# A change to a kernel

A Trainium2 kernel in raw Bass. Each change is traced through the code before it is run; then its result is given, and at the end why.

## The inputs

From the reference program:

~~~python
kernel_name = 'mk_conv_seq_d4_conv_nchw64_r4_9de1a8'
~~~

The reference program's inputs, by name, type and shape:

~~~text
x: float32 [8, 16, 64, 64]
L0_conv_ln_w: float32 [16]
L0_conv_ln_b: float32 [16]
L0_conv_w01: float32 [16, 1, 1, 7]
L0_conv_b01: float32 [16]
L0_conv_w11: float32 [16, 1, 1, 11]
L0_conv_b11: float32 [16]
L0_conv_w21: float32 [16, 1, 1, 21]
L0_conv_b21: float32 [16]
L0_conv_w02: float32 [16, 1, 7, 1]
L0_conv_b02: float32 [16]
L0_conv_w12: float32 [16, 1, 11, 1]
L0_conv_b12: float32 [16]
L0_conv_w22: float32 [16, 1, 21, 1]
L0_conv_b22: float32 [16]
L0_conv_proj_w: float32 [16, 16]
L0_conv_proj_b: float32 [16]
L1_conv_gauss_kernel: float32 [9, 9]
L1_conv_w1: float32 [16, 32]
L1_conv_b1: float32 [32]
L1_conv_w2: float32 [32, 1]
L1_conv_b2: float32 [1]
L2_conv_shift1: float32 [1, 16, 1, 1]
L2_conv_shift2: float32 [1, 16, 1, 1]
L2_conv_weight: float32 [16, 16, 3, 3]
L2_conv_w1: float32 [1, 16, 1, 1]
L2_conv_gamma: float32 [16]
L2_conv_beta: float32 [16]
L2_conv_running_mean: float32 [16]
L2_conv_running_var: float32 [16]
L3_conv_gauss_kernel: float32 [9, 9]
L3_conv_w1: float32 [16, 32]
L3_conv_b1: float32 [32]
L3_conv_w2: float32 [32, 1]
L3_conv_b2: float32 [1]
~~~

## The kernel

This version passes the check below. Parts that the changes do not touch are left out, as marked.

~~~python
from contextlib import ExitStack
import numpy as np
import concourse.bass as bass
from concourse import mybir
F32 = mybir.dt.float32
F32R = mybir.dt.float32r
ALU = mybir.AluOpType
ACT = mybir.ActivationFunctionType
P = 128
B, C, H, W = 8, 16, 64, 64
HEADS = 8
CP = C // HEADS
PIX = H * W
BANK = 512
ROWS = BANK // W
CHUNKS = PIX // BANK
PXT = PIX // P
KW = (21, 11, 7)
CENTRE = KW[0] // 2
BAND = H + W - 1
KG = 9
R = KG // 2
BLK = 8
PADDED = H + 2 * R
CB = W // BLK
RB = H // BLK
QC = 2 * BLK
HIDDEN = 32
HALF = B // 2
OFF_BAND = -1e34
TAPS = 9
LN_EPS = 1e-5
L2_EPS_SQ = 1e-24
NORM_EPS = 1e-5
VECS = ["ln_w", "ln_b", "proj_b", "shift1", "shift2", "gamma", "beta", "mean", "var", "w1",
        "g1_b1", "g1_b2", "g3_b1", "g3_b2"]
VEC = {name: i for i, name in enumerate(VECS)}
def spread(ap, shape):
    return ap.broadcast_to(list(shape))
def build(nc, d, band, out):
    keep = ExitStack()
    with keep:
        def sb(stack, name, shape):
            return stack.enter_context(nc.sbuf_tensor(name, shape, F32))
        def sem(name):
            return keep.enter_context(nc.semaphore(name))
        ident = sb(keep, "ident", [P, P])
        vec = sb(keep, "vec", [P, len(VECS)])
        pad_a = sb(keep, "pad_a", [P, PADDED, PADDED])
        ps = keep.enter_context(nc.psum_tensor("ps", [P, 8, BANK], F32))
# ... lines 51 to 56 left out
        with ExitStack() as l0:
# ... lines 58 to 67 left out
            with ExitStack() as ln:
                l0_norm(nc, sem, lambda n, s: sb(ln, n, s), d, ident, vec, pad_a, ps, x0,
                        xrow, xcol, toep, onehot, beta, projblk, const_in, later, band, x_again)
            o1c = sb(l0, "o1c", [P, HEADS, B, W])
            o2r = sb(l0, "o2r", [P, HEADS, B, H])
            with ExitStack() as cv:
                l0_conv(nc, sem, lambda n, s: sb(cv, n, s), ident, onehot, ps, xrow, xcol, toep, projblk,
                        beta, o1c, o2r, rn)
            attn_c = sb(l0, "attn_c", [P, B, HEADS, W])
            attn_r = sb(l0, "attn_r", [P, B, HEADS, H])
            with ExitStack() as hd:
                after = l0_out(sem, lambda n, s: sb(hd, n, s), vec, ps, x0, x_again, attn_c, attn_r,
                               later["outblk"], pad_a,
                               [t[:].rearrange("p n b h -> p (n b h)").rearrange("p (q a l) -> p q a l", q=2, l=32)
                                for t in (xrow, xcol)])
                l0_attention(nc, sem, lambda n, s: sb(hd, n, s), ident, ps,
                             xrow, o1c, xcol, o2r, rn, attn_c, attn_r, after)
        pad_b = sb(keep, "pad_b", [P, PADDED, PADDED])
        norm = sb(keep, "norm", [P, 2])
        wb = keep.enter_context(nc.sbuf_tensor("wb", [P, TAPS, P], F32R))
        with ExitStack() as g:
            negative = sb(g, "negative", [P, TAPS * P])
            raw, raw_in = later["c_weight"]
            wb_ready = sem("wb_ready")
            blur(nc, sem, lambda n, s: sb(g, "g1_" + n, s), "g1", later, ident, vec, ps, pad_a, norm, pad_b, None,
                 beside=lambda dve: binary_weights(dve, raw, negative, wb, raw_in, wb_ready))
        with ExitStack() as c:
            binconv(nc, sem, lambda n, s: sb(c, n, s),
                    lambda n, s: c.enter_context(nc.sbuf_tensor(n, s, F32R)), vec, ps, wb, norm, pad_a, pad_b)
        with ExitStack() as g:
            blur(nc, sem, lambda n, s: sb(g, "g3_" + n, s), "g3", later, ident, vec, ps, pad_b, norm, None, out)
def turned_view(lay):
    return lay[:].rearrange("p n b h -> p (n b h)").rearrange("p (m i) -> p m i", i=32)
def l0_norm(nc, sem, sb, d, ident, vec, pad_a, ps, x0, xrow, xcol, toep, onehot, beta,
# ... lines 102 to 143 left out
    CONSTS = 8
    with nc.Block() as block:
# ... lines 146 to 167 left out
        def _(pool):
            pool.memset(pad_a[:], 0.0).then_inc(zeroed, 1)
            pool.wait_ge(windows_in, 16 * 4)
            pool.wait_ge(const_in, 16 * CONSTS)
            pool.tensor_tensor(toep[:, 0].rearrange("p c (k w) -> p c k w", k=2),
                               spread(windows[:, 0, :, ::-1].unsqueeze(2), [P, C, 2, W]),
                               spread(mask[:, 0].unsqueeze(1).unsqueeze(3), [P, C, 2, W]), ALU.mult)\
                .then_inc(toep_ready, 1)
            pool.tensor_tensor(toep[:, 1].rearrange("p c (h k) -> p c h k", k=2),
                               spread(windows[:, 1, :, ::-1].unsqueeze(3), [P, C, H, 2]),
                               spread(mask[:, 1].unsqueeze(1).unsqueeze(1), [P, C, H, 2]), ALU.mult)\
                .then_inc(toep_ready, 1)
        @block.tensor
        def _(pe):
# ... lines 182 to 197 left out
            for a in range(2):
                pe.wait_ge(xc_copied, 1 + a)
                pe.wait_ge(var_out[a], 1)
                for c in range(4):
                    tr = pe.transpose(ps[:, a, P * c:P * c + P], var_row[:, BANK * a + P * c:BANK * a + P * c + P],
                                      ident[:])
                tr.then_inc(var_turned, 1)
            pe.wait_ge(bias_read, 1)
            for t in range(PXT):
                if t % 4 == 0:
                    for cp in range(CP):
                        pe.wait_ge(rstd_wide[cp], t // 4 + 1)
                tr = pe.transpose(ps[:, t // 4, P * (t % 4):P * (t % 4) + P],
                                  wide[:, t].rearrange("p c b n -> p (c b n)"), ident[:])
                if t % 4 == 3:
                    tr.then_inc(rstd_spread, 1)
            for base, lines in ((0, sq[:].rearrange("p (i m) -> p i m", m=P)),
                                (CHUNKS, sq[:].rearrange("p (m i) -> p i m", m=P))):
                for g in range(CHUNKS):
# ... lines 217 to 220 left out
                    for i in range(4):
                        tr = pe.transpose(ps[:, g, P * i:P * i + P], lines[:, 4 * g + i], ident[:])
                    tr.then_inc(turned, 1)
        def turned_out(lay, g):
            return turned_view(lay)[:, :, 4 * g:4 * g + 4].rearrange("p m i -> p i m")
        def turned_in(g):
            return ps[:, g, :].rearrange("p (i m) -> p i m", m=P)
        def widen(copy, j, cp):
            tiles = slice(4 * j, 4 * j + 4)
            copy(wide[:, tiles, cp], spread(rstd[:, tiles, :].unsqueeze(3), [P, 4, B, HEADS]))\
                .then_inc(rstd_wide[cp], 1)
        @block.scalar
        def _(act):
            act.dma_start(taps[:], d["taps"]).then_inc(taps_in, 16)
            for t, name in ((meansel, "meansel"), (ident, "ident"), (vec, "vec"), (bias_lhs, "bias_lhs"),
                            (bias_rhs, "bias_rhs"), (onehot, "onehot"), (mask, "mask"), (projblk, "projblk")):
                act.dma_start(t[:], d[name]).then_inc(const_in, 16)
# ... lines 238 to 290 left out
def l0_conv(nc, sem, sb, ident, onehot, ps, xrow, xcol, toep, projblk, beta, o1c, o2r, rn):
# ... lines 292 to 298 left out
    def channels(t, n):
        return turned_view(lay[t]).rearrange("p (c b n) i -> p n c b i", c=CP, b=B)[:, n]
# ... lines 301 to 317 left out
    JOBS = 2 * CHUNKS
    TENSORS = ((xrow, 1, 0, 0), (o1c, 2, 0, 1), (xcol, 3, 1, 0), (o2r, 0, 1, 1))
    SUM_BANK, NORM_BANK = 6, 7
    STRIP = 16
    ON_POOL = (2, 5, 7)
    def lines(t, inner, strip, side):
        across, along = slice(STRIP * strip, STRIP * strip + STRIP), slice(32 * side, 32 * side + 32)
        if inner == 0:
            return img[t][:, across, along]
        return img[t][:, along, across].rearrange("p h (w o) -> p w h o", o=2)
    def wait_evacuated(eng, j, on_v, on_s):
        eng.wait_ge(on_v, j // 2 + 1)
        if j > 0:
            eng.wait_ge(on_s, (j + 1) // 2)
    with nc.Block() as block:
        @block.tensor
        def _(pe):
# ... lines 335 to 342 left out
            for j in range(JOBS):
# ... lines 344 to 350 left out
                for i in range(4):
                    mm = pe.transpose(ps[:, j % 4, P * i:P * i + P], turned_view(lay[t])[:, :, 4 * g + i], ident[:])
                mm.then_inc(turn_mm, 1)
            def norm_sums(i, half):
                heads = range(4 * half, 4 * half + 4)
                pe.wait_ge(squared_p, len(ON_POOL) * i + sum(m <= heads[-1] for m in ON_POOL))
                pe.wait_ge(squared_s, (HEADS - len(ON_POOL)) * i + sum(m not in ON_POOL for m in range(heads[-1] + 1)))
                for m in heads:
                    q = 32 * (m % 4)
                    mm = pe.matmul(ps[q:q + 32, SUM_BANK, :], onehot[:, 2 * TENSORS[i][1] + half, :], sqs[:, m, :],
                                   start=(i == 0 and half == 0), stop=(i == 3 and half == 1))
                mm.then_inc(summed, 1)
# ... lines 363 to 385 left out
            for k in range(4):
                tr = pe.transpose(ps[:, NORM_BANK, P * k:P * k + P], sums[:, P * k:P * k + P], ident[:])
            tr.then_inc(nsq_mm, 1)
        @block.gpsimd
        def _(pool):
            for i in range(len(TENSORS)):
                pool.wait_ge(proj_out, CHUNKS * (i + 1))
                for m in ON_POOL:
                    if i > 0:
                        pool.wait_ge(summed, 2 * (i - 1) + m // 4 + 1)
                    src = TENSORS[i][0][:, m].rearrange("p b h -> p (b h)")
                    pool.tensor_tensor(sqs[:, m, :], src, src, ALU.mult).then_inc(squared_p, 1)
# ... lines 398 to 414 left out
            def act_square(i, m):
                act.wait_ge(proj_out, CHUNKS * (i + 1))
                if i > 0:
                    act.wait_ge(summed, 2 * (i - 1) + m // 4 + 1)
                act.activation(sqs[:, m, :], TENSORS[i][0][:, m].rearrange("p b h -> p (b h)"),
                               ACT.Square).then_inc(squared_s, 1)
# ... lines 421 to 457 left out
def l0_attention(nc, sem, sb, ident, ps, o1r, o1c, o2c, o2r, rn, attn_c, attn_r, after):
# ... lines 459 to 465 left out
    V = H + 1
# ... lines 467 to 479 left out
    QUAD = [(64 * cp, 64 * cp + 64) for cp in range(CP)]
    NORM, SCORE, OUT = (0, 1), (2, 3), ((4, 5), (6, 7))
    def wait_apart(eng, semaphore, value):
        eng.wait_ge(semaphore, value)
        eng.nop(nofuse=True)
    def is0(m):
        return isinstance(m, int) and m == 0
    def head(lay, m):
        return lay[:, bass.ds(m, 1)].rearrange("p o b h -> p (o b h)")
    def flat(t):
        return t[:].rearrange("p b h -> p (b h)")
    def spread_norms(pe, m, s, pair):
        if pair == 0:
            pe.wait_ge(rn_head, m + 1)
        for t in (2 * pair, 2 * pair + 1):
            if not (is0(m) and pair == 0):
                pe.wait_ge(unit, 4 * m + t - 1)
            for k in range(4):
                tr = pe.transpose(ps[:, NORM[t % 2], P * k:P * k + P],
                                  spread(rnh[s][:, 4 * t + k:4 * t + k + 1], [P, P]), ident[:])
            tr.then_inc(rn_spread, 1)
    def scores(pe, m, s):
        for t, (q, k) in enumerate(((q1[s], k1), (q2[s], k2))):
            pe.wait_ge(unit, 4 * m + 2 * t + 2)
            for b in range(B):
                for lo, hi in QUAD:
                    mm = pe.matmul(ps[lo:hi, SCORE[t], 64 * b:64 * b + 64], k[:, b, :], q[:, b, :],
                                   start=True, stop=True)
            mm.then_inc(score_mm, 1)
    def outputs(pe, m, s, t):
        wait_apart(pe, exped, 2 * m + t + 1)
        wait_apart(pe, v_head, 2 * m + t + 1)
        if not is0(m):
            wait_apart(pe, attn_out, 2 * m + t - 1)
        for first in range(2):
            for b0 in range(B // 2):
                for i, (b, bank) in enumerate(((b0, OUT[t][0]), (b0 + 4, OUT[t][1]))):
                    lo, hi = QUAD[first ^ i]
                    mm = pe.matmul(ps[lo:hi, bank, V * b0:V * b0 + V], e[t][lo:hi, b, :],
                                   v[s][t][lo:hi, b, :], start=True, stop=True)
        mm.then_inc(av_mm, 1)
    def pe_head(pe, m, s, more):
        scores(pe, m, s)
        for t in range(2):
            if more:
                spread_norms(pe, m + 1, 1 - s, t)
            outputs(pe, m, s, t)
    def values(act, m, s):
        for t, src in enumerate((o1c, o2r)):
            if not (isinstance(m, int) and m < 2):
                act.wait_ge(av_mm, 2 * (m - 2) + t + 1)
            act.copy(v[s][t][:, :, 0:H], head(src, m).rearrange("p (b h) -> p b h", b=B)).then_inc(v_head, 1)
    def act_head(act, m, s, more):
        for t in range(2):
            act.wait_ge(score_mm, 2 * m + t + 1)
            act.activation(flat(e[t]), ps[:, SCORE[t], :], ACT.Exp).then_inc(exped, 1)
        if more:
            values(act, m + 1, 1 - s)
    def normalise(dve, m, s, pair):
        dst = ((q1[s], k1), (q2[s], k2))[pair]
        src = ((o2r, o1r), (o1c, o2c))[pair]
        if not (isinstance(m, int) and m < 2):
            dve.wait_ge(attn_out, 2 * (m - 2) + 2)
        for i in range(2):
            t = 2 * pair + i
            dve.wait_ge(rn_spread, 4 * m + t + 1)
            dve.tensor_tensor(flat(dst[i]), head(src[i], m), ps[:, NORM[i], :], ALU.mult).then_inc(unit, 1)
    def finish(dve, m, s, t):
        sums = ps[:, OUT[t][0]:OUT[t][1] + 1, 0:HALF * V].rearrange("p k (b c) -> p k b c", c=V)
        dve.wait_ge(av_mm, 2 * m + t + 1)
        if not is0(m):
            dve.wait_ge(averaged, 2 * m + t - 1)
        dve.reciprocal(rz[t][:].rearrange("p (k b) -> p k b", k=2), sums[:, :, :, H]).then_inc(rz_ready, 1)
        dve.wait_ge(rz_ready, 2 * m + t + 1)
        if not is0(m):
            dve.wait_ge(attn_out, 2 * m + t - 1)
        dve.tensor_tensor(mean[t][:].rearrange("p (k b) h -> p k b h", k=2), sums[:, :, :, 0:H],
                          spread(rz[t][:].rearrange("p (k b) -> p k b", k=2).unsqueeze(3), [P, 2, HALF, H]),
                          ALU.mult).then_inc(averaged, 1)
        dve.wait_ge(averaged, 2 * m + t + 1)
        dst = (attn_c, attn_r)[t][:, :, bass.ds(m, 1), :].rearrange("p b o h -> p b (o h)")
        dve.tensor_tensor(dst, mean[t][:], (q2, q1)[t][s][:], ALU.add).then_inc(attn_out, 1)
    def dve_head(dve, m, s, more):
        for t in range(2):
            if more:
                normalise(dve, m + 1, 1 - s, t)
            finish(dve, m, s, t)
    def norms(pool, m, s):
        if not (isinstance(m, int) and m < 2):
            pool.wait_ge(rn_spread, 4 * (m - 1))
        pool.tensor_copy(rnh[s][:], rn[:, bass.ds(16 * m, 16)]).then_inc(rn_head, 1)
    def pool_head(pool, m, s, more):
        if more:
            norms(pool, m + 1, 1 - s)
    def heads_of(eng, head_steps):
        for m in range(2):
            head_steps(eng, m, m, True)
        with eng.Fori(0, 2) as i:
            for p in range(2):
                head_steps(eng, 2 * i + 2 + p, p, True)
        for m in range(HEADS - 2, HEADS):
            head_steps(eng, m, m % 2, m + 1 < HEADS)
    def wait_attention(eng, t):
        eng.wait_ge(unit, 4 * HEADS)
        eng.wait_ge(attn_out, 2 * HEADS - 1 + t)
    out_tensor, out_scalar, out_vector = after
    with nc.Block() as block:
        @block.tensor
        def _(pe):
            for pair in range(2):
                spread_norms(pe, 0, 0, pair)
            pe.wait_ge(ones_set, 2 * 2)
            heads_of(pe, pe_head)
            out_tensor(pe, wait_attention)
        @block.scalar
        def _(act):
            values(act, 0, 0)
            heads_of(act, act_head)
            out_scalar(act, wait_attention)
        @block.vector
        def _(dve):
            for pair in range(2):
                normalise(dve, 0, 0, pair)
            heads_of(dve, dve_head)
            out_vector(dve, wait_attention)
        @block.gpsimd
        def _(pool):
            norms(pool, 0, 0)
            for s in range(2):
                for t in range(2):
                    pool.memset(v[s][t][:, :, H:V], 1.0).then_inc(ones_set, 1)
            heads_of(pool, pool_head)
def l0_out(sem, sb, vec, ps, x0, x_again, attn_c, attn_r, out_weights, pad, turned):
    bias2 = sb("bias2", [P, 1])
    cols_turned = sem("o_cols_turned")
    rows_turned = sem("o_rows_turned")
    projected = sem("o_projected")
    added = sem("o_added")
    bias2_ready = sem("o_bias2")
    outblk, outblk_in = out_weights
    turned_c, turned_r = turned
    columns = attn_c[:].rearrange("p (q b) n w -> p q w (b n)", q=2)
    rows = attn_r[:].rearrange("p (q b) n h -> p q h (b n)", q=2)
    HALF_H, HALF_W, STRIP = H // 2, W // 2, 16
    def corner(g):
        strip, right = divmod(g, 2)
        return STRIP * strip, HALF_W * right, strip // 2, right
    def on_tensor(pe, wait_attention):
        def project(g):
            top, left, low, right = corner(g)
            first = top - HALF_H * low
            for q in range(2):
                pe.matmul(ps[64 * q:64 * q + 64, g, :], outblk[:, low, :],
                          turned_c[:, q, left:left + HALF_W, first:first + STRIP].rearrange("p w h -> p h w"),
                          start=True, stop=False)
            for q in range(2):
                mm = pe.matmul(ps[64 * q:64 * q + 64, g, :], outblk[:, right, :],
                               turned_r[:, q, top:top + STRIP, :], start=False, stop=True)
            mm.then_inc(projected, 1)
        pe.wait_ge(outblk_in, 16)
        pe.wait_ge(cols_turned, 2 * 4)
        for g in range(CHUNKS):
            if g % 2 == 0:
                pe.wait_ge(rows_turned, 2 * (g // 2) + 2)
            project(g)
    def on_scalar(act, wait_attention):
        wait_attention(act, 0)
    def on_vector(dve, wait_attention):
        pb = vec[:, VEC["proj_b"]:VEC["proj_b"] + 1]
        dve.tensor_tensor(bias2[:], pb, pb, ALU.add).then_inc(bias2_ready, 1)
        dve.wait_ge(bias2_ready, 1)
        wait_attention(dve, 1)
        for j in range(4):
            for q in range(2):
                part = slice(STRIP * j, STRIP * j + STRIP)
                dve.transpose(turned_c[:, q, part], columns[:, q, part]).then_inc(cols_turned, 1)
        def add(g):
            top, left, low, right = corner(g)
            dve.wait_ge(projected, g + 1)
            dve.scalar_tensor_tensor(
                out=pad[:, R + top:R + top + STRIP, R + left:R + left + HALF_W],
                in0=ps[:, g, :].rearrange("p (h w) -> p h w", w=HALF_W), scalar=bias2[:, 0:1],
                in1=x0[:].rearrange("p (h w) -> p h w", w=W)[:, top:top + STRIP, left:left + HALF_W],
                op0=ALU.add, op1=ALU.add).then_inc(added, 1)
        dve.wait_ge(x_again, 16)
        for j in range(4):
            for q in range(2):
                part = slice(STRIP * j, STRIP * j + STRIP)
                dve.transpose(turned_r[:, q, part], rows[:, q, part]).then_inc(rows_turned, 1)
            if j > 0:
                add(2 * j - 2)
                add(2 * j - 1)
        add(CHUNKS - 2)
        add(CHUNKS - 1)
    return on_tensor, on_scalar, on_vector
def blur(nc, sem_, sb, tag, later, ident, vec, ps, pad, norm, to_clear, out, beside=None):
    def sem(name):
        return sem_(f"{tag}_{name}")
    names = (tag + "_w1", tag + "_w2", tag + "_gband", "gmask")
    w1, w2, gband_in, gmask = (later[name][0] for name in names)
    arrived = [later[name][1] for name in names]
    gband = sb("exponents", [P, 2, BLK * BLK])
    tile = [sb(f"tile{s}", [P, CB, BLK, QC]) for s in range(2)]
    xt = [sb(f"xt{s}", [P, CB, B, 2 * C]) for s in range(2)]
    hid = sb("hid", [P, 2, CB, BLK, BLK])
    relu = sb("relu", [P, P])
    ks_sq = sb("ks_sq", [P, P])
    one = sb("one", [P, 1])
    srow = [sb(f"srow{s}", [P, P]) for s in range(2)]
    scl = [sb(f"scl{s}", [P, 4, B]) for s in range(2)]
    wgt = [[sb(f"wgt{s}{k}", [P, 2, 2, CB, BLK * BLK]) for k in range(HALF)] for s in range(2)]
    num = [sb(f"num{s}", [P, BANK]) for s in range(2)]
    rz = sb("rzb", [P, 4, HALF])
    mix = sb("mix", [P, 4, B, C])
    stats = sb("stats", [P, RB, 6])
    mv = sb("mv", [P, 2])
    std = sb("stdb", [P, 2])
    shift = sb("shift", [P, 1])
    result = sb("result", [P, PIX]) if out is not None else None
    s_dram = nc.dram_tensor(f"{tag}_s_rows", (RB, B, BANK), F32, kind="Internal").ap()
    BY_DVE, BY_POOL = (0, 1, 4, 5), (2, 3, 6, 7)
    s_wide = [[sb(f"s_wide{s}{j}", [P, CB, BLK * BLK]) for j in range(len(BY_POOL))] for s in range(2)]
    const_ready = sem("const_ready")
    band_ready = sem("band_ready")
    staged = sem("staged")
    staged_a = sem("staged_a")
    xt_mm = sem("xt_mm")
    xt_out = sem("xt_out")
    hid_mm = sem("hid_mm")
    hid_out = sem("hid_out")
    ks_mm = sem("ks_mm")
    ks_squared = sem("ks_squared")
    ks_turned = sem("ks_turned")
    small = sem("small")
    s_stored = sem("s_stored")
    s_in = [[sem(f"s_in{s}{i}") for i in range(2)] for s in range(2)]
    scl_spread = sem("scl_spread")
    logit = sem("logit")
    logit_p = sem("logit_p")
    weight = sem("weight")
    blurred = sem("blurred")
    num_out = sem("num_out")
    num_turned = sem("num_turned")
    rz_ready = sem("rz_ready")
    mixed = sem("mixed")
    low_mm = sem("low_mm")
    enhanced = sem("enhanced")
    stat = sem("stat")
    tail = sem("tail")
    rooted = sem("rooted")
    finished = [sem(f"finished{k}") for k in range(2)]
    stored = sem("stored")
    O_BANK, NT_BANK, XT_BANK, MLP_BANK = 4, 5, 6, 7
    def is0(r):
        return r == 0
    def image(r, v):
        return v if r == 0 else BY_DVE[v]
    def nth(r, v):
        return v if r == 0 else B + len(BY_DVE) * (r - 1) + v
    def weights_of(s, b):
        return wgt[s][b // 2][:, b % 2]
    def pe_hidden(pe, r):
        if r == 1 or r == 2:
            pe.wait_ge(xt_out, r)
        elif r > 2:
            pe.wait_ge(xt_out, r - 1)
            pe.wait_ge(small, 3 * r)
        rows = slice(BLK * r + R, BLK * r + R + BLK)
        for i, bank in enumerate((MLP_BANK, XT_BANK)):
            mm = pe.matmul(ps[:, bank, :], w1[:, i, :], pad[:, rows, R:R + W], start=True, stop=True)
        mm.then_inc(hid_mm, 1)
    def pe_ks(pe, r):
        pe.wait_ge(hid_out, r + 1)
        for i in range(2):
            for k in range(4):
                px = hid[:, i, 2 * k:2 * k + 2].rearrange("p t r c -> p (t r c)")
                mm = pe.matmul(ps[32 * k:32 * k + 32, MLP_BANK, 0:P], w2[:, i, :], px,
                               start=(i == 0), stop=(i == 1))
        mm.then_inc(ks_mm, 1)
    def pe_ks_turn(pe, r, s):
        pe.wait_ge(small, 3 * r + 2)
        pe.transpose(ps[:, MLP_BANK, P:2 * P], srow[s][:], ident[:]).then_inc(ks_turned, 1)
    def pe_xt(pe, g, s):
        pe.wait_ge(staged, g + 1)
        if g >= 2:
            pe.wait_ge(staged_a, g - 1)
        pe.wait_ge(small, 3 * g + 3 if g < 2 else min(3 * g + 6, 3 * RB))
        for cb in range(CB):
            bank = (XT_BANK, MLP_BANK)[cb // 4]
            tr = pe.transpose(ps[:, bank, P * (cb % 4):P * (cb % 4) + P],
                              tile[s][:, cb].rearrange("p r c -> p (r c)"), ident[:])
        tr.then_inc(xt_mm, 1)
    def pe_spread(pe, r, s, v):
        if v == 0:
            pe.wait_ge(small, 3 * r + 3)
        if nth(r, v) >= 4:
            pe.wait_ge(logit, nth(r, v) - 3)
        b = image(r, v)
        for k in range(4):
            tr = pe.transpose(ps[:, nth(r, v) % 4, P * k:P * k + P], spread(scl[s][:, k, b:b + 1], [P, P]), ident[:])
        tr.then_inc(scl_spread, 1)
    def pe_blur(pe, r, s, i, part):
        if part == 0:
            pe.wait_ge(weight, 4 * r + 2 * i + 2)
            pe.wait_ge(xt_out, r + 2)
            if not (is0(r) and i == 0):
                pe.wait_ge(num_out, 2 * r + i)
        for cb in range(4 * part, 4 * part + 4):
            for t in range(2):
                for j in range(HALF):
                    b = HALF * i + j
                    mm = pe.matmul(ps[32 * j:32 * j + 32, O_BANK, 64 * cb:64 * cb + 64],
                                   xt[(s + t) % 2][:, cb, b, :], weights_of(s, b)[:, t, cb, :],
                                   start=(t == 0), stop=(t == 1))
        if part == 1:
            mm.then_inc(blurred, 1)
    def pe_turn(pe, r, i):
        pe.wait_ge(num_out, 2 * r + i + 1)
        if i == 1:
            pe.wait_ge(mixed, 2 * r + 1)
        elif not is0(r):
            pe.wait_ge(enhanced, r)
        for k in range(4):
            tr = pe.transpose(ps[:, NT_BANK, P * k:P * k + P], num[i][:, P * k:P * k + P], ident[:])
        tr.then_inc(num_turned, 1)
    def pe_low(pe, r):
        pe.wait_ge(mixed, 2 * r + 2)
        for k in range(4):
            px = mix[:, k].rearrange("p b c -> p (b c)")
            tr = pe.transpose(ps[:, NT_BANK, P * k:P * k + P], px, ident[:])
        tr.then_inc(low_mm, 1)
    def pe_first_row(pe):
        pe_spread(pe, 0, 0, 4)
        pe_spread(pe, 0, 0, 5)
        pe_ks_turn(pe, 1, 1)
        pe_spread(pe, 0, 0, 6)
        pe_spread(pe, 0, 0, 7)
        pe_xt(pe, 1, 1)
        pe_hidden(pe, 2)
        pe_ks(pe, 2)
        pe_spread(pe, 1, 1, 0)
        pe_spread(pe, 1, 1, 1)
        pe_ks_turn(pe, 2, 0)
        pe_blur(pe, 0, 0, 0, 0)
        pe_spread(pe, 1, 1, 2)
        pe_hidden(pe, 3)
        pe_blur(pe, 0, 0, 0, 1)
        pe_spread(pe, 1, 1, 3)
        pe_ks(pe, 3)
    def pe_row(pe, r, s):
        pe_blur(pe, r - 1, 1 - s, 1, 0)
        pe_turn(pe, r - 1, 0)
        if r + 2 < RB:
            pe_ks_turn(pe, r + 2, s)
        pe_blur(pe, r - 1, 1 - s, 1, 1)
        if r + 1 < RB:
            pe_spread(pe, r + 1, 1 - s, 0)
            pe_spread(pe, r + 1, 1 - s, 1)
        if r < RB:
            pe_xt(pe, r + 1, 1 - s)
        pe_turn(pe, r - 1, 1)
        if r < RB:
            pe_blur(pe, r, s, 0, 0)
        if r + 1 < RB:
            pe_spread(pe, r + 1, 1 - s, 2)
        if r + 3 < RB:
            pe_hidden(pe, r + 3)
        if r < RB:
            pe_blur(pe, r, s, 0, 1)
        pe_low(pe, r - 1)
        if r + 1 < RB:
            pe_spread(pe, r + 1, 1 - s, 3)
        if r + 3 < RB:
            pe_ks(pe, r + 3)
    def act_hidden(act, r):
        act.wait_ge(hid_mm, r + 1)
        if not is0(r):
            act.wait_ge(ks_mm, r)
        for i, bank in enumerate((MLP_BANK, XT_BANK)):
            ins = act.activation(hid[:, i].rearrange("p k r c -> p r k c"),
                                 ps[:, bank, :].rearrange("p (r k c) -> p r k c", r=BLK, k=CB), ACT.Relu,
                                 bias=vec[:, VEC[tag + "_b1"]:VEC[tag + "_b1"] + 1], scale=1.0)
        ins.then_inc(hid_out, 1)
    def act_square(act, r):
        act.wait_ge(small, 3 * r + 1)
        act.activation(ks_sq[:], relu[:], ACT.Square, bias=one[:, 0:1], scale=20.0).then_inc(ks_squared, 1)
    def act_xt(act, g, s):
        act.wait_ge(xt_mm, g + 1)
        if not (g < 2):
            act.wait_ge(blurred, 2 * (g - 1))
        act.copy(xt[s][:, :, :, 0:C], ps[:, XT_BANK:MLP_BANK + 1, :].rearrange("p h (k b m) -> p (h k) b m", k=4, b=B))\
            .then_inc(xt_out, 1)
    def act_weight(act, r, s, pair):
        on_dve = [v for v in range(B if r == 0 else len(BY_DVE)) if image(r, v) // 2 == pair]
        on_pool = [j for j, b in enumerate(BY_POOL) if r > 0 and b // 2 == pair]
        if on_dve:
            act.wait_ge(logit, nth(r, on_dve[-1]) + 1)
        if on_pool:
            act.wait_ge(logit_p, len(BY_POOL) * (r - 1) + on_pool[-1] + 1)
        w = wgt[s][pair][:].rearrange("p b t k m -> p (b t k m)")
        act.activation(w, w, ACT.Exp).then_inc(weight, 1)
    def act_stage(act, g, s):
        act.wait_ge(xt_mm, g - 1)
        act.copy(*half_tile(g, s, 1)).then_inc(staged_a, 1)
    def act_first_row(act):
        act_weight(act, 0, 0, 0)
        act_square(act, 1)
        act_weight(act, 0, 0, 1)
        act_xt(act, 1, 1)
        act_stage(act, 2, 0)
        act_hidden(act, 2)
        act_square(act, 2)
        act_weight(act, 0, 0, 2)
        act_hidden(act, 3)
        act_weight(act, 0, 0, 3)
    def act_row(act, r, s):
        if r + 2 < RB:
            act_square(act, r + 2)
        act_weight(act, r, s, 1)
        act_weight(act, r, s, 0)
        act_xt(act, r + 1, 1 - s)
        if r + 2 <= RB:
            act_stage(act, r + 2, s)
        act_weight(act, r, s, 3)
        if r + 3 < RB:
            act_hidden(act, r + 3)
        act_weight(act, r, s, 2)
    def dve_relu(dve, r):
        dve.wait_ge(ks_mm, r + 1)
        if not is0(r):
            dve.wait_ge(ks_squared, r)
        dve.tensor_scalar(relu[:], ps[:, MLP_BANK, 0:P], vec[:, VEC[tag + "_b2"]:VEC[tag + "_b2"] + 1],
                          0.0, ALU.add, ALU.max).then_inc(small, 1)
    def dve_inverse(dve, r, s):
        dve.wait_ge(ks_squared, r + 1)
        if not (r < 3):
            dve.wait_ge(s_stored, 64 * (r - 2))
        dve.reciprocal(srow[s][:], ks_sq[:]).then_inc(small, 1)
    def dve_scale(dve, r, s):
        dve.wait_ge(ks_turned, r + 1)
        ks = ps[:, MLP_BANK, P:2 * P].rearrange("p (k m) -> p k m", k=4)[:, :, 0:B]
        dve.tensor_copy(scl[s][:], ks).then_inc(small, 1)
    def dve_logit(dve, r, s, v):
        dve.wait_ge(scl_spread, nth(r, v) + 1)
        b = image(r, v)
        if not (r < 2):
            dve.wait_ge(blurred, 2 * r + b // 4 - 3)
        shape = [P, 2, CB, BLK * BLK]
        s_in_ps = ps[:, nth(r, v) % 4, :].rearrange("p (k m) -> p k m", k=CB).unsqueeze(1)
        dve.tensor_tensor(weights_of(s, b), spread(gband[:].unsqueeze(2), shape), spread(s_in_ps, shape),
                          ALU.mult).then_inc(logit, 1)
    def dve_num(dve, r, i):
        dve.wait_ge(blurred, 2 * r + i + 1)
        if not is0(r):
            dve.wait_ge(num_turned, 2 * r + i - 1)
        dve.tensor_copy(num[i][:], ps[:, O_BANK, :]).then_inc(num_out, 1)
    def dve_mix(dve, r, i):
        nt = ps[:, NT_BANK, :].rearrange("p (k b m) -> p k b m", k=4, b=HALF)
        dve.wait_ge(num_turned, 2 * r + i + 1)
        dve.reciprocal(rz[:], nt[:, :, :, C]).then_inc(rz_ready, 1)
        dve.wait_ge(rz_ready, 2 * r + i + 1)
        if i == 0 and not is0(r):
            dve.wait_ge(low_mm, r)
        dve.tensor_tensor(mix[:, :, HALF * i:HALF * i + HALF, :], nt[:, :, :, 0:C],
                          spread(rz[:].unsqueeze(3), [P, 4, HALF, C]), ALU.mult).then_inc(mixed, 1)
    def dve_enhance(dve, r):
        dve.wait_ge(low_mm, r + 1)
        rows = pad[:, slice(BLK * r + R, BLK * r + R + BLK), R:R + W].rearrange("p r (k c) -> p r k c", c=BLK)
        low = ps[:, NT_BANK, :].rearrange("p (k r c) -> p r k c", k=CB, r=BLK)
        dve.tensor_tensor(rows, rows, low, ALU.add).then_inc(enhanced, 1)
    def dve_stats(dve, r):
        dve.wait_ge(enhanced, r + 1)
        dve.bn_stats(stats[:, r, :],
                     pad[:, slice(BLK * r + R, BLK * r + R + BLK), R:R + W]).then_inc(stat, 1)
    def dve_first_row(dve):
        dve_logit(dve, 0, 0, 0)
        dve_logit(dve, 0, 0, 1)
        dve_relu(dve, 1)
        dve_logit(dve, 0, 0, 2)
        dve_inverse(dve, 1, 1)
        dve_logit(dve, 0, 0, 3)
        dve_scale(dve, 1, 1)
        dve_logit(dve, 0, 0, 4)
        dve_relu(dve, 2)
        dve_logit(dve, 0, 0, 5)
        dve_inverse(dve, 2, 0)
        dve_logit(dve, 0, 0, 6)
        dve_scale(dve, 2, 0)
        dve_logit(dve, 0, 0, 7)
        dve_num(dve, 0, 0)
    def dve_row(dve, r, s):
        if r + 2 < RB:
            dve_relu(dve, r + 2)
        if r < RB:
            dve_logit(dve, r, s, 0)
        if r + 2 < RB:
            dve_inverse(dve, r + 2, s)
        if r < RB:
            dve_logit(dve, r, s, 1)
        if r + 2 < RB:
            dve_scale(dve, r + 2, s)
        dve_mix(dve, r - 1, 0)
        dve_num(dve, r - 1, 1)
        if r < RB:
            dve_logit(dve, r, s, 2)
            dve_logit(dve, r, s, 3)
        dve_mix(dve, r - 1, 1)
        if r < RB:
            dve_num(dve, r, 0)
        dve_enhance(dve, r - 1)
        dve_stats(dve, r - 1)
    def half_tile(g, s, odd):
        cols = pad[:, BLK * g:BLK * g + BLK, BLK * odd:BLK * odd + W]
        return (tile[s][:].rearrange("p (k o) r c -> p o k r c", o=2)[:, odd],
                cols.rearrange("p r (k c) -> p k r c", c=QC))
    def pool_stage(pool, g, s):
        if g >= 2:
            pool.wait_ge(xt_mm, g - 1)
        else:
            pool.tensor_copy(*half_tile(g, s, 1))
        pool.tensor_copy(*half_tile(g, s, 0)).then_inc(staged, 1)
    def pool_logit(pool, r, s, j):
        b = BY_POOL[j]
        if j % 2 == 0:
            pool.wait_ge(s_in[s][j // 2], 16 * min(2, len(BY_POOL) - j) * ((r + s) // 2))
        if not (r < 2):
            pool.wait_ge(blurred, 2 * r + b // 4 - 3)
        shape = [P, 2, CB, BLK * BLK]
        pool.tensor_tensor(weights_of(s, b), spread(gband[:].unsqueeze(2), shape),
                           spread(s_wide[s][j][:].unsqueeze(1), shape), ALU.mult).then_inc(logit_p, 1)
    def pool_row(pool, r, s):
        for j in range(len(BY_POOL)):
            pool_logit(pool, r, s, j)
        if r + 2 <= RB:
            pool_stage(pool, r + 2, s)
    def quarter(j):
        return (pad[:, R + 16 * j:R + 16 * j + 16, R:R + W],
                result[:, j * PIX // 4:(j + 1) * PIX // 4].rearrange("p (h w) -> p h w", w=W))
    with nc.Block() as block:
        @block.sync
        def _(sp):
            for r in range(1, RB):
                sp.wait_ge(small, 3 * r + 2)
                for k in range(4):
                    sp.dma_start(s_dram[r, :, P * k:P * k + P], srow[r % 2][32 * k:32 * k + B, :]).then_inc(s_stored, 16)
                sp.wait_ge(s_stored, 64 * r)
                for j, b in enumerate(BY_POOL):
                    if r >= 3:
                        sp.wait_ge(logit_p, len(BY_POOL) * (r - 3) + j + 1)
                    row = bass.AP(tensor=s_dram.tensor, offset=(r * B + b) * BANK, ap=[[0, P], [1, BANK]])
                    sp.dma_start(s_wide[r % 2][j][:].rearrange("p k m -> p (k m)"), row).then_inc(s_in[r % 2][j // 2], 16)
            if out is not None:
                for j in range(4):
                    sp.wait_ge(finished[j % 2], j // 2 + 1)
                    cols = slice(j * PIX // 4, (j + 1) * PIX // 4)
                    sp.dma_start(out[:, cols], result[:, cols]).then_inc(stored, 16)
                sp.wait_ge(stored, 16 * 4)
        @block.gpsimd
        def _(pool):
            pool_stage(pool, 0, 0)
            for s in range(2):
                pool.memset(xt[s][:, :, :, C:2 * C], 0.0).then_inc(const_ready, 1)
            pool.wait_ge(const_ready, 2)
            for s in range(2):
                pool.memset(xt[s][:, :, :, C:C + 1], 1.0).then_inc(const_ready, 1)
            pool_stage(pool, 1, 1)
            pool.wait_ge(band_ready, 2)
            pool_stage(pool, 2, 0)
            for r in range(1, RB):
                pool_row(pool, r, r % 2)
            if to_clear is not None:
                pool.memset(to_clear[:], 0.0).then_inc(sem("cleared"), 1)
        @block.tensor
        def _(pe):
            for a in arrived:
                pe.wait_ge(a, 16)
            pe_hidden(pe, 0)
            pe_ks(pe, 0)
            pe_ks_turn(pe, 0, 0)
            for v in range(4):
                pe_spread(pe, 0, 0, v)
            pe_xt(pe, 0, 0)
            pe_hidden(pe, 1)
            pe_ks(pe, 1)
            pe.wait_ge(const_ready, 4)
            pe_first_row(pe)
            for r in range(1, RB + 1):
                pe_row(pe, r, r % 2)
        @block.scalar
        def _(act):
            act.wait_ge(band_ready, 1)
            act_hidden(act, 0)
            act_square(act, 0)
            act_xt(act, 0, 0)
            act_hidden(act, 1)
            act_first_row(act)
            for r in range(1, RB):
                act_row(act, r, r % 2)
            act.wait_ge(tail, 2)
            act.activation(std[:, 1:2], std[:, 0:1], ACT.Sqrt).then_inc(rooted, 1)
            if out is not None:
                act.wait_ge(tail, 5)
                for j in range(1, 4, 2):
                    rows, dst = quarter(j)
                    act.activation(dst, rows, ACT.Identity, bias=shift[:, 0:1], scale=norm[:, 1:2])\
                        .then_inc(finished[1], 1)
        @block.vector
        def _(dve):
            dve.memset(one[:], 1.0).then_inc(band_ready, 1)
            for a in arrived:
                dve.wait_ge(a, 16)
            dve.scalar_tensor_tensor(out=gband[:].rearrange("p t m -> p (t m)"),
                                     in0=gband_in[:].rearrange("p t m -> p (t m)"), scalar=-4.5,
                                     in1=gmask[:].rearrange("p t m -> p (t m)"),
                                     op0=ALU.mult, op1=ALU.add).then_inc(band_ready, 1)
            if beside is not None:
                beside(dve)
            dve_relu(dve, 0)
            dve_inverse(dve, 0, 0)
            dve_scale(dve, 0, 0)
            dve.wait_ge(band_ready, 2)
            dve_first_row(dve)
            for r in range(1, RB + 1):
                dve_row(dve, r, r % 2)
            dve.wait_ge(stat, RB)
            dve.bn_aggr(mv[:], stats[:].rearrange("p r s -> p (r s)")).then_inc(tail, 1)
            dve.wait_ge(tail, 1)
            dve.tensor_scalar(std[:, 0:1], mv[:, 1:2], NORM_EPS, None, ALU.add).then_inc(tail, 1)
            dve.wait_ge(rooted, 1)
            dve.reciprocal(norm[:, 1:2], std[:, 1:2]).then_inc(tail, 1)
            dve.tensor_copy(norm[:, 0:1], mv[:, 0:1]).then_inc(tail, 1)
            if out is not None:
                dve.wait_ge(tail, 4)
                dve.scalar_tensor_tensor(out=shift[:], in0=norm[:, 0:1], scalar=-1.0, in1=norm[:, 1:2],
                                         op0=ALU.mult, op1=ALU.mult).then_inc(tail, 1)
                for j in range(0, 4, 2):
                    rows, dst = quarter(j)
                    dve.tensor_scalar(dst, rows, norm[:, 0:1], norm[:, 1:2], ALU.subtract, ALU.mult)\
                        .then_inc(finished[0], 1)
def binary_weights(dve, raw, negative, wb, loaded, ready):
    dve.wait_ge(loaded, 16)
    dve.tensor_scalar(negative[:], raw[:], 0.0, None, ALU.is_lt).then_inc(ready, 1)
    dve.wait_ge(ready, 1)
    dve.scalar_tensor_tensor(out=wb[:].rearrange("p t m -> p (t m)"), in0=raw[:], scalar=0.0,
                             in1=negative[:], op0=ALU.is_gt, op1=ALU.subtract).then_inc(ready, 1)
def binconv(nc, sem_, sb, sbr, vec, ps, wb, norm, pad, pad_to):
    def sem(name):
        return sem_("c_" + name)
    HALO = H + 2
    high = sbr("high", [P, HALO, HALO])
    rest = sbr("rest", [P, HALO, HALO])
    tap1 = sb("tap1", [P, TAPS])
    tapk = sb("tapk", [P, 3, 3])
    colk = sb("colk", [P, 3, 3])
    edge = sb("edge", [P, 3, 3])
    shift_map = sb("shift_map", [P, ROWS + 2, W])
    bn = sb("bn", [P, 4])
    resid = [sb(f"resid{s}", [P, ROWS, W]) for s in range(2)]
    lin = [sb(f"lin{s}", [P, ROWS, W]) for s in range(2)]
    bn_step = sem("bn_step")
    rooted = sem("rooted")
    normed = sem("normed")
    rounded = sem("rounded")
    split = sem("split")
    tap_mm = sem("tap_mm")
    map_step = sem("map_step")
    conv_mm = sem("conv_mm")
# ... lines 1147 to 1150 left out
    TAP_BANK = 7
    def piece_rows(g):
        return (0 if g == 0 else ROWS * g + 2), ROWS * g + ROWS + 2
    def piece(t, g, off=0):
        first, last = piece_rows(g)
        return t[:, off + first:off + last, off:off + HALO]
    def fresh(g):
        first, last = max(0, piece_rows(g)[0] - 1), min(H, piece_rows(g)[1] - 1)
        return pad[:, R + first:R + last, R:R + W]
    def chunk(t, g):
        return t[:, R + ROWS * g:R + ROWS * g + ROWS, R:R + W]
    with nc.Block() as block:
# ... lines 1163 to 1183 left out
        def _(act):
            for g in range(CHUNKS):
                act.wait_ge(normed, g + 1)
                act.copy(piece(high, g), piece(pad, g, R - 1)).then_inc(rounded, 1)
                if g == 1:
                    act.wait_ge(bn_step, 1)
                    act.activation(bn[:, 3:4], bn[:, 2:3], ACT.Sqrt).then_inc(rooted, 1)
        @block.vector
        def _(dve):
            def normalise(g):
                dve.tensor_scalar(fresh(g), fresh(g), norm[:, 0:1], norm[:, 1:2], ALU.subtract, ALU.mult)\
                    .then_inc(normed, 1)
            def rest_of(g):
                dve.wait_ge(rounded, g + 1)
                dve.tensor_tensor(piece(rest, g), piece(pad, g, R - 1), piece(high, g).bitcast(F32),
                                  ALU.subtract).then_inc(split, 1)
# ... lines 1200 to 1237 left out
            for rows, cls in ((slice(0, 1), 0), (slice(1, ROWS + 1), 1), (slice(ROWS + 1, ROWS + 2), 2)):
                n = rows.stop - rows.start
                for cols, ccls in ((slice(0, 1), 0), (slice(1, W - 1), 1), (slice(W - 1, W), 2)):
                    dve.tensor_copy(shift_map[:, rows, cols],
                                    spread(edge[:, cls:cls + 1, ccls:ccls + 1], [P, n, cols.stop - cols.start]))\
                        .then_inc(map_step, 1)
            for g in range(CHUNKS):
# ... lines 1245 to 1265 left out
def shape_constants():
    ident = np.eye(P, dtype=np.float32)
    plane_b = (np.arange(P) // HEADS) % B
    same = plane_b[:, None] == plane_b[None, :]
    centre = (ident - same / C).astype(np.float32)
    meansel = ((plane_b[:, None] == np.arange(32)) / C).astype(np.float32)
    qi, qj = np.divmod(np.arange(P), QC)
# ... lines 1273 to 1279 left out
    onehot = np.tile(np.eye(8, 32, dtype=np.float32), (P, 1, 1))
    return {"ident": ident, "centre": centre, "meansel": meansel,
            "onehot": onehot, "mask": mask, "gmask": gmask}, (u, v, inside)
def lay_out(i):
# ... lines 1284 to 1339 left out
def kernel(**inputs):
    import concourse.bacc as bacc
    from concourse.bass_utils import run_bass_kernel_spmd
    arrays = lay_out(inputs)
    nc = bacc.Bacc("TRN2", target_bir_lowering=False, num_devices=1)
    d = {k: nc.dram_tensor(f"in_{k}", x.shape, F32, kind="ExternalInput").ap() for k, x in arrays.items()}
    out = nc.dram_tensor("out", (B, C, H, W), F32, kind="ExternalOutput").ap()
    band = nc.dram_tensor("band", (2 * C, BAND), F32, kind="Internal").ap()
    build(nc, d, band, out.rearrange("b c h w -> (b c) (h w)"))
    r = run_bass_kernel_spmd(nc, [{f"in_{k}": x for k, x in arrays.items()}], core_ids=[0])
    return r.results[0]["out"]
~~~

## The check

Each version is built for the chip and then run in the instruction-level simulator with its race detector on. The run must end, and the outputs must be finite and agree with the reference within bounds. A version can fail by a data race, a semaphore race, a deadlock, NaN or inf, wrong values, a read of memory that it has not written, or a refusal by the build. The simulator fills memory that was never written with NaN and refuses most reads of bytes that still belong to an earlier tile.

## Change 1, to the kernel above

~~~diff
--- before.py
+++ after.py
@@ -697,7 +697,7 @@
     shift = sb("shift", [P, 1])
     result = sb("result", [P, PIX]) if out is not None else None
     s_dram = nc.dram_tensor(f"{tag}_s_rows", (RB, B, BANK), F32, kind="Internal").ap()
-    BY_DVE, BY_POOL = (0, 1, 4, 5), (2, 3, 6, 7)
+    BY_DVE, BY_POOL = (0, 1, 2, 4, 5), (3, 6, 7)
     s_wide = [[sb(f"s_wide{s}{j}", [P, CB, BLK * BLK]) for j in range(len(BY_POOL))] for s in range(2)]
     const_ready = sem("const_ready")
     band_ready = sem("band_ready")
@@ -831,6 +831,8 @@
         pe_turn(pe, r - 1, 0)
         if r + 2 < RB:
             pe_ks_turn(pe, r + 2, s)
+        if r < RB:
+            pe_spread(pe, r, s, 4)
         pe_blur(pe, r - 1, 1 - s, 1, 1)
         if r + 1 < RB:
             pe_spread(pe, r + 1, 1 - s, 0)
@@ -895,15 +897,15 @@
     def act_row(act, r, s):
         if r + 2 < RB:
             act_square(act, r + 2)
+        act_weight(act, r, s, 0)
         act_weight(act, r, s, 1)
-        act_weight(act, r, s, 0)
         act_xt(act, r + 1, 1 - s)
         if r + 2 <= RB:
             act_stage(act, r + 2, s)
-        act_weight(act, r, s, 3)
+        act_weight(act, r, s, 2)
         if r + 3 < RB:
             act_hidden(act, r + 3)
-        act_weight(act, r, s, 2)
+        act_weight(act, r, s, 3)
     def dve_relu(dve, r):
         dve.wait_ge(ks_mm, r + 1)
         if not is0(r):
@@ -978,11 +980,13 @@
             dve_logit(dve, r, s, 1)
         if r + 2 < RB:
             dve_scale(dve, r + 2, s)
+        if r < RB:
+            dve_logit(dve, r, s, 2)
         dve_mix(dve, r - 1, 0)
         dve_num(dve, r - 1, 1)
         if r < RB:
-            dve_logit(dve, r, s, 2)
             dve_logit(dve, r, s, 3)
+            dve_logit(dve, r, s, 4)
         dve_mix(dve, r - 1, 1)
         if r < RB:
             dve_num(dve, r, 0)
~~~

### Trace

1. Hunks in order.
   - `BY_DVE` becomes (0,1,2,4,5) and `BY_POOL` (3,6,7). This touches `nth`, `image`, `s_wide`, the `s_in` counts, and the `logit` and `logit_p` counts.
   - `pe_row` gains `pe_spread(pe, r, s, 4)` after `pe_ks_turn(pe, r + 2, s)`. It reads `scl[s]`, writes PSUM bank `nth % 4` and increments `scl_spread`.
   - `act_row` reorders its weights to pairs 0,1,2,3.
   - `dve_row` moves logit 2 before `dve_mix` and adds logit 4 after logit 3.

2. Space: `s_wide` loses one tile per slot, so SBUF use only falls. Image 2 stays in `wgt[s][1][:, 0]`, and `weights_of` is unchanged.

3. Do the `s_in` counts still match? With three pool images, j=0 and j=1 share `s_in[s][0]`, and j=2 has `s_in[s][1]`. The wait is 16·min(2, 3-j)·((r+s)//2). At r=1 that is 32 and 16, at r=3 it is 64 and 32, and at r=7 it is 128 and 64. Each equals the full total. The SP queue refills for r only after `logit_p >= 3(r-3)+j+1`, which is row r-2's own read. The counts hold.

4. Numbering: nth(1,v) = 8+v and nth(2,v) = 13+v. PE spread order is (1,0..3) in the first row, then in row 1 (1,4) and (2,0..3). That ascends. Spread (1,4) is index 12, bank 0, and waits `logit >= 9`, so logit index 8 has finished reading bank 0. Spread (2,3) is index 16, bank 0, and waits `logit >= 13`. Banks 0-3 are guarded.

5. Weights: for r=1, pair 0 waits `logit` 10, pair 1 waits `logit` 11 and `logit_p` 1, pair 2 waits `logit` 13, and pair 3 waits `logit_p` 3. `pe_blur` half 0 needs `weight` 4r+2, which is now pairs 0 and 1. Half 1 needs 4r+4. Both cover their four images. The overwrite two rows later waits `blurred >= 2r + b//4 - 3`, the matching half of row r-2.

6. Is there a cycle? In row r the PE spread (r,4) needs logit (r,0), which DVE issues after `dve_relu(r+2)`; that needs `ks_mm` from the previous PE row. Logit (r,2) needs a spread from the previous row. Spread (r+1,1) needs logit (r,2), now ahead of `dve_mix`. Logit (r,4) needs spread (r,4), already issued. ACT pair 2 needs logit (r,4), and then `act_hidden(r+3)` feeds `pe_ks` at the end of the PE row. Every arrow points backwards, so nothing locks. At r=8 the `r < RB` guards drop the new calls.

7. What protects `scl[s]` while spread (r,4) reads it? The new call reads `spread(scl[s][:, k, b:b + 1], [P, P])` with b=5. The writer of the same buffer is `dve_scale(dve, r + 2, s)`: `dve.tensor_copy(scl[s][:], ks)`. Its only wait is `dve.wait_ge(ks_turned, r + 1)` for its own row argument, that is `ks_turned >= r+3` here.

8. Row 1, s=1: PE issues `pe_ks_turn(3, 1)`, which raises `ks_turned` to 4, and only then spread (1,4), four transposes reading `scl[1]`. DVE row 1 runs relu 3, logit (1,0), inverse 3, logit (1,1), then scale 3 into `scl[1]` on `ks_turned >= 4`. The increment comes from an instruction before the readers. PSUM page "PSUM — Partial Sum Buffer" of the Trainium skill says matmuls complete in program order; that order makes the turn cover earlier spreads only, not the later one.

9. Could another wait order them? Spread (1,4) waits `small >= 3r+3` only when v is 0, and otherwise `logit >= 9`, which precedes scale 3. DVE's latest spread wait before scale 3 is `scl_spread >= 10` in logit (1,1); the new spread is count 13. Logit (1,2), now before the mixes, comes after scale and needs count 11. Count 13 is first awaited in logit (1,4), later again. The read and the overwrite are unordered both ways, so image 5 may be scaled with row 3's factors.

10. Old placement: spreads 0-3 of row r were issued in PE row r-1, before `pe_ks_turn(r+2)`, so `ks_turned` covered them. In the first row, spreads 4-7 of row 0 sit before `pe_ks_turn(pe, 2, 0)`. Only the fifth spread is outside. The gap recurs for r=1 to 5, while `r + 2 < RB`, in both blurs.

11. Remaining places: `pool_logit` operands are SBUF only. Deciding lines of binconv, build, evacuate, lay_out and shape_constants are partly left out and untouched by the diff. The finding is the unordered PE read and DVE write of `scl[1]` at row 1. Wrong values would be its consequence on some schedules, while the race detector should meet the missing order first.

Verdict before the run: it fails with a data race (chance of passing: 4 in 100).

### Result

The version failed with a data race.

~~~text
RaceCondition: Single-core race (core 0)
WRITE(g1_scl1) without proper synchronization with prior op READ(g1_scl1) which is PE instruction #1262, but this WRITE is only synchronized with PE instructions through #1261.
Prior Instruction I-2672 :  PE Matmult wait:S[g1_logit]>=9 out=[dt.float32@ps_set:[[4096, 128], [1, 128]]] in=[dt.float32@ident_set:[[128, 128], [1, 128]], dt.float32@g1_scl1_set+5:[[32, 128], [0, 128]]] start_tensor_calc=True stop_tensor_calc=True is_transpose=True tile_size=(128, 128) tile_position=(0, 0) 
Current Instruction I-4293 : DVE TensorCopy wait:S[g1_ks_turned]>=4 out=[dt.float32@g1_scl1_set:[[32, 128], [1, 32]]] in=[dt.float32@ps_set+3712:[[4096, 128], [32, 4], [1, 8]]]  update:S[g1_small]++1
~~~

## Trying a fix

Steps 8 and 9 found this fault. PE instruction #1262 is the last transpose of spread (1,4), waiting `g1_logit` >= 9; the write of `g1_scl1` is scale 3, whose `g1_ks_turned` >= 4 reaches only #1261 or earlier. Issuing the spread before that turn suffices.

~~~diff
--- before.py
+++ after.py
@@ -830,8 +830,8 @@
         pe_blur(pe, r - 1, 1 - s, 1, 0)
         pe_turn(pe, r - 1, 0)
+        if r < RB:
+            pe_spread(pe, r, s, 4)
         if r + 2 < RB:
             pe_ks_turn(pe, r + 2, s)
-        if r < RB:
-            pe_spread(pe, r, s, 4)
         pe_blur(pe, r - 1, 1 - s, 1, 1)
         if r + 1 < RB:
~~~

The turn that raises `ks_turned` to r+3 now follows the fifth spread, so `dve_scale` for row r+2 waits for that read in every row of both blurs. The new risk is a cycle, but spread (r,4) needs only logit (r,0), which precedes inverse r+2 and scale r+2 on DVE. Spread order, banks and counts stay as they were. A second hidden fault is possible but none appears in the recounted waits. Chance of passing: 92 in 100.

The patched version passed the check.

The run confirms the order: the turn now follows the fifth spread. It is a cure, keeping the whole split; only the turn's place ahead of four transposes is given up. It was not run on a chip. One slip in the try: "the last transpose of spread (1,4)" is the first, since `g1_scl1_set+5` is k=0, b=5 and later k add 8 each. One patch mends `g1` and `g3`.

## Why change 1 failed

The deciding rule, from the message and the code: a wait on the increment of a PE matmul or transpose covers PE work up to the incrementing instruction and nothing issued after it. Before the change each spread of row r stood ahead of `pe_ks_turn` of row r+2.

A chip is exposed too: the Trainium skill's "Trainium Architecture — The Big Picture" calls unsynced concurrent access to one memory a real hazard.

The trace in hindsight. The verdict before the run was right, and by the real cause. Steps 7 to 9 decided it, and their buffer, waits and reader are those of the message; step 10 gave the rows concerned. The patched version keeps the image split, the weight order and the moved logits, so its pass settles for the checker what steps 3 to 6 argued about `s_in`, PSUM banks and deadlock. Step 9's wrong scaling of image 5 remains a possibility: no run showed it.

To carry over. When, within one Block, a read of a reused buffer is moved or added on PE, check that some wait of the next writer covers it: for instance, the read is issued before the PE matmul or transpose whose increment that writer already waits for, or the writer also waits for an increment on the reading PE instruction or on a later PE matmul or transpose. A wait on an earlier PE instruction does not cover it.
